# A change to a kernel

A Trainium2 kernel in raw Bass. Each change is traced through the code before it is run; then its result is given, and at the end why.

## The inputs

From the reference program:

~~~python
kernel_name = 'mk_macaron_d1_jaxref_r8_7b8864'
_drawn_inputs = setup_inputs
def setup_inputs(seed: int=0):
    np.random.seed(seed)
    _w = jnp.asarray
    def _L0_attn_setup():
        import jax, jax.numpy as jnp
        import numpy as np
        B, S, E, H, G = (2, 256, 256, 16, 4)
        D = E // H
        key = jax.random.key(seed)
        ks = jax.random.split(key, 7)
        scale = 1.0 / np.sqrt(E)
        x = jax.random.normal(ks[0], (B, S, E), dtype=jnp.float32)
        Wq = jax.random.normal(ks[1], (H, E, D), dtype=jnp.float32) * scale
        bq = jax.random.normal(ks[2], (H, D), dtype=jnp.float32) * 0.02
        Wk = jax.random.normal(ks[3], (G, E, D), dtype=jnp.float32) * scale
        bk = jax.random.normal(ks[4], (G, D), dtype=jnp.float32) * 0.02
        Wv = jax.random.normal(ks[5], (G, E, D), dtype=jnp.float32) * scale
        bv = jax.random.normal(ks[6], (G, D), dtype=jnp.float32) * 0.02
        return {'x': x, 'Wq': Wq, 'bq': bq, 'Wk': Wk, 'bk': bk, 'Wv': Wv, 'bv': bv}
    _L0_attn_in = _L0_attn_setup()
    def _L0_ffn_setup():
        import jax, jax.numpy as jnp
        import numpy as np
        H, I, E = (256, 512, 8)
        B, S = (2, 256)
        key = jax.random.key(seed)
        ks = jax.random.split(key, 5)
        scale = 0.02
        return {'hidden_states': jax.random.normal(ks[0], (B, S, H), dtype=jnp.float32), 'router_w': jax.random.normal(ks[1], (H, E), dtype=jnp.float32) * scale, 'gate_w': jax.random.normal(ks[2], (E, H, I), dtype=jnp.float32) * scale, 'up_w': jax.random.normal(ks[3], (E, H, I), dtype=jnp.float32) * scale, 'down_w': jax.random.normal(ks[4], (E, I, H), dtype=jnp.float32) * scale}
    _L0_ffn_in = _L0_ffn_setup()
    _d = {'L0_attn_x': _L0_attn_in['x'], 'L0_attn_Wq': _L0_attn_in['Wq'], 'L0_attn_bq': _L0_attn_in['bq'], 'L0_attn_Wk': _L0_attn_in['Wk'], 'L0_attn_bk': _L0_attn_in['bk'], 'L0_attn_Wv': _L0_attn_in['Wv'], 'L0_attn_bv': _L0_attn_in['bv'], 'L0_ffn_router_w': _L0_ffn_in['router_w'], 'L0_ffn_gate_w': _L0_ffn_in['gate_w'], 'L0_ffn_up_w': _L0_ffn_in['up_w'], 'L0_ffn_down_w': _L0_ffn_in['down_w']}
    _x0 = _d['L0_attn_x']
    _d['L0_attn_x'] = jax.random.normal(jax.random.fold_in(jax.random.key(seed), 1), (8, 256, 256), dtype=_x0.dtype)
    del _x0
    return _d
def setup_inputs(seed=0):
    import zlib
    import numpy as np
    out = dict(_drawn_inputs(seed))
    spreads = {}
    factors = {'L0_attn_bq': 8.0,
     'L0_attn_bk': 8.0,
     'L0_ffn_router_w': 4.376,
     'L0_ffn_gate_w': 4.08,
     'L0_ffn_up_w': 4.045,
     'L0_ffn_down_w': 4.043}
    for name, (base, spread) in spreads.items():
        noise = np.random.default_rng([zlib.crc32(name.encode()), seed]).standard_normal(out[name].shape)
        drawn = base * np.exp(spread * noise) if base else spread * noise
        out[name] = jnp.asarray(drawn.astype(out[name].dtype))
    for name, factor in factors.items():
        out[name] = (out[name] * factor).astype(out[name].dtype)
    return out
~~~

## The kernel

This version passes the check below. Parts that the changes do not touch are left out, as marked.

~~~python
from contextlib import ExitStack, nullcontext
import concourse.bass as bass
import numpy as np
from concourse import mybir
F32 = mybir.dt.float32
BF16 = mybir.dt.bfloat16
I32 = mybir.dt.int32
ALU = mybir.AluOpType
ACT = mybir.ActivationFunctionType
AX = mybir.AxisListType
P = 128
B, S, H = 8, 256, 256
T = B * S
NT = T // P
C = H // P
TB = S // P
NE, I = 8, 512
IC = I // P
NS = NT + NE - 1
WE = 3 * C * I
NH, NG, D = 16, 4, 16
HG = NH // NG
PAD = 2 * T
EPS = 1e-5
RSQRT_MAGIC = float(0x5F3759DF)
NEG = -1e30
Q_PART = (0, 0, 0, 2, 1, 1)
K_PART = (2, 1, 0, 0, 0, 1)
# ... lines 29 to 34 stand in the diff
CONST_N = sum(CONST.values())
CONSTB = {"identb": P, "before": P, "ones": P, "iota": P, "mask": HG * P}
CONSTB_AT = dict(zip(CONSTB, np.cumsum([0] + list(CONSTB.values())[:-1]).tolist()))
CONSTB_N = sum(CONSTB.values())
def split_partitions(a, n):
    (row, p), *cols = a.ap
    return bass.AP(a.tensor, a.offset, [[row * (p // n), n], [row, p // n], [1, int(np.prod([c for _, c in cols]))]])
def constants():
    p = np.arange(P)
    f = np.zeros((P, CONST_N), np.float32)
    b = np.zeros((P, CONSTB_N), np.float32)
    def put(a, at, name, v):
        v = np.asarray(v, np.float32).reshape(-1, np.asarray(v).shape[-1])
        a[:, at[name]:at[name] + v.shape[1]] = v
    put(f, CONST_AT, "ident", np.eye(P))
    put(f, CONST_AT, "c128", np.arange(NS + 1)[None] * P)
    put(f, CONST_AT, "desc", NE - np.arange(NE)[None])
    put(f, CONST_AT, "lower", (np.arange(NE)[None, :] < np.arange(NE)[:, None]).reshape(1, -1))
    put(f, CONST_AT, "jrow", np.arange(NS)[None])
    toks = np.zeros((P, NT, 2))
# ... lines 55 to 57 left out
    put(b, CONSTB_AT, "identb", np.eye(P))
# ... lines 59 to 61 left out
    put(b, CONSTB_AT, "mask", np.tile(np.where(p[None, :] > p[:, None], NEG, 0.0), (1, HG)))
    return f, b
def macaron(nc, x, wq, bq, wk, bk, wv, bv, router, gate, up, down, constf, constb, zrow,
            out):
    with ExitStack() as ctx:
        def sb(name, shape, dt=F32):
            return ctx.enter_context(nc.sbuf_tensor(name, shape, dt))
# ... lines 69 to 78 left out
        xn = sb("xn", [P, 2, TB, H])
        xnT = sb("xnT", [P, 2, C, S])
        xnr = sb("xnr", [P, TB, H])
        xnrT = sb("xnrT", [P, C, S])
        wr = sb("wr", [P, C, NE])
        wq_s = sb("wq_s", [P, C, NH * D])
        wk_s = sb("wk_s", [P, C, NG * D])
        wv_s = sb("wv_s", [P, C, NG * D])
        bq_s = sb("bq_s", [P, 2])
        bk_s = sb("bk_s", [NG * D, 1])
        bv_s = sb("bv_s", [P, NG * D])
# ... lines 90 to 94 left out
        hv = sb("hv", [P, NT], I32)
        rs = sb("rs", [P, NT], I32)
        nw = sb("nw", [P, NT])
        lg = sb("lg", [P, NT, NE])
        sg = sb("sg", [P, NT, NE])
        mx = sb("mx", [P, NT])
        eq = sb("eq", [P, NT, NE])
        pm = sb("pm", [P, NT])
        oh = sb("oh", [P, NT, NE], BF16)
        tot = sb("tot", [P, NE])
        tgt = sb("tgt", [P, NE, NT])
        ntl = sb("ntl", [P, NE])
        lw = sb("lw", [P, NE, NE])
        bt = sb("bt", [P, 3, NE])
        rk = sb("rk", [P, NT, NE])
        pos = sb("pos", [P, NT])
        eg = sb("eg", [1, NS, NE])
        ef = sb("ef", [1, 2, NS])
        eoff = sb("eoff", [1, NS + 1], I32)
# ... lines 114 to 120 stand in the diff
        R1 = sb("R1", [P, NT, P], BF16)
        J5 = sb("J5", [P, NT, 5, NS], BF16)
        sl = sb("sl", [P, 5, NS])
        tf = sb("tf", [P, 2, NS])
        sidx = sb("sidx", [P, NS], I32)
        gidx = sb("gidx", [P, NS], I32)
        mp2 = sb("mp2", [P, 2, NS])
        area = sb("area", [P, QB * (NH + NG) * S // 2])
        xn0 = area[:, 0:NT * H].rearrange("p (t f) -> p t f", t=NT)
        lgT = area[0:NE, NT * H:NT * H + T]
        def part(at, *shape):
            n = int(np.prod(shape))
            names = "abc"[:len(shape)]
            v = area[:, at:at + n]
            if len(shape) > 1:
                v = v.rearrange(f"p ({' '.join(names)}) -> p {' '.join(names)}",
                                **dict(zip(names, shape)))
            return v, at + n
        xg, used = part(0, XG, 2 * H)
        xT, used = part(used, 2, C, P)
        sil, used = part(used, 2, I)
        hh, used = part(used, 2, I)
        hT, used = part(used, 2, IC, P)
# ... lines 144 to 153 stand in the diff
        V = sb("V", [P, VB, TB, NG, 2 * D])
        mxa = sb("mxa", [P, 2, TB, NH])
        nmx = sb("nmx", [P, TB, NH], BF16)
        mT = sb("mT", [NH, S], BF16)
        fin = sb("fin", [1, 2])
        PT = sb("PT", [P, 2, 3 * 512])
        OT = sb("OT", [P, 2, S])
        rc = sb("rc", [P, TB, HG])
        at = sb("at", [P, TB, HG * D])
        bank = [ctx.enter_context(nc.psum_tensor(f"bank{i}", [P, 512], F32)) for i in range(8)]
        bankm = bank[6][:, 0:P].bitcast(BF16)
        def cst(name):
            return cf[:, CONST_AT[name]:CONST_AT[name] + CONST[name]]
        def cstb(name):
            return cb[:, CONSTB_AT[name]:CONSTB_AT[name] + CONSTB[name]]
        ident, identb = cst("ident"), cstb("identb")
        rsf = rs[:].bitcast(F32)
        s_x = [sem(f"s_x{b}") for b in range(B)]
        s_cst = sem("s_cst")
# ... lines 173 to 175 left out
        s_const = sem("s_const")
        dve = sem("dve")
        pool = sem("pool")
        s_st = [sem(f"s_st{k}") for k in range(3)]
        s_rs = [sem(f"s_rs{k}") for k in range(3)]
        s_xn = [sem(f"s_xn{k}") for k in range(3)]
        s_xp = [sem(f"s_xp{k}") for k in range(3)]
        s_xs = [sem(f"s_xs{k}") for k in range(3)]
# ... lines 184 to 213 left out
        a_q32 = sem("a_q32")
        a_k32 = sem("a_k32")
        a_v = sem("a_v")
        a_qh = sem("a_qh")
        a_qr = sem("a_qr")
        a_qm = sem("a_qm")
        a_ql = sem("a_ql")
        a_qs = [sem(f"a_qs{i}") for i in range(QB)]
        a_a = sem("a_a")
        a_am = sem("a_am")
        a_nm = sem("a_nm")
        a_mp = sem("a_mp")
        a_ms = sem("a_ms")
        a_mq = [sem(f"a_mq{i}") for i in range(QB)]
        a_st = sem("a_st")
        a_e = sem("a_e")
        a_pm = sem("a_pm")
        a_o = sem("a_o")
        a_os = sem("a_os")
        a_ot = sem("a_ot")
# ... lines 234 to 240 stand in the diff
        def ln_sums(k, t, seen):
            if t % TB == 0:
                nc.vector.wait_ge((s_x, s_x2)[k][t // TB], 16)
            nc.vector.bn_stats(bn[:, t, :], xt[:, t, :]).then_inc(dve, 1)
            seen[0] += 1
        def ln_stats(k, i, seen):
            t0, t1 = tiles(k, i)
            nc.vector.wait_ge(dve, seen[0])
            for t in range(t0, t1):
                nc.vector.bn_aggr(mv[:, t, :], bn[:, t, :]).then_inc(dve, 1)
            seen[0] += t1 - t0
            nc.vector.wait_ge(dve, seen[0])
            link(nc.vector.tensor_scalar(ve[:, t0:t1], mv[:, t0:t1, 1], EPS, None, ALU.add), seen)
            link(nc.vector.tensor_scalar(hv[:, t0:t1], ve[:, t0:t1].bitcast(I32), 1, None,
                                         ALU.arith_shift_right), seen)
            nc.vector.tensor_scalar(rs[:, t0:t1], hv[:, t0:t1], -1.0, RSQRT_MAGIC,
                                    ALU.mult, ALU.add).then_inc(s_st[k], 1)
        def link(ins, seen):
            seen[0] += 1
# ... lines 260 to 268 left out
        def newton(v, r, n, done, seen):
# ... lines 270 to 276 left out
            last.then_inc(done, 1)
        def newton_dve(v, r, n, done, seen, k=0, beside=()):
# ... lines 279 to 295 left out
            last.then_inc(done, 1)
        def ln_newton(k, i, seen):
            t0, t1 = tiles(k, i)
            v, r, n = ve[:, t0:t1], rsf[:, t0:t1], nw[:, t0:t1]
            (nc.gpsimd if i else nc.vector).wait_ge(s_st[k], i + 1)
            if i:
                newton(v, r, n, s_rs[k], seen)
            else:
                newton_dve(v, r, n, s_rs[k], seen, k, range(*tiles(k, 1)))
        def of_round(a, b):
            a = a.rearrange("p (b t) -> p b t", t=TB)
# ... lines 307 to 310 left out
        def round_tiles(b):
            return ([TB * (b - 1) + i for i in range(TB)] if b >= 1 else []) + \
                   ([TB * (b + 5) + i for i in range(TB)] if b + 5 < B else [])
        def round_stats_next(b, seen):
            nc.vector.wait_ge(s_x2[b + 5], 16)
            for t in range(TB * (b + 5), TB * (b + 6)):
                mark(nc.vector.bn_stats(bn[:, t, :], xt[:, t, :]), seen)
        def round_stats_done(b, seen):
            nc.vector.wait_ge(a_x3, NG * b)
            for t in range(TB * (b - 1), TB * b):
                mark(nc.vector.bn_stats(bn[:, t, :], xt[:, t, :]), seen)
        def round_aggr(b, seen):
            nc.vector.wait_ge(dve, seen[0])
            for t in round_tiles(b):
                mark(nc.vector.bn_aggr(mv[:, t, :], bn[:, t, :]), seen)
        def round_eps(b, seen):
            nc.vector.wait_ge(dve, seen[0])
            mark(nc.vector.tensor_scalar(of_round(ve[:], b), of_round(mv[:, :, 1], b), EPS, None, ALU.add), seen)
        def round_half(b, seen):
            nc.vector.wait_ge(dve, seen[0])
            mark(nc.vector.tensor_scalar(of_round(hv[:], b), of_round(ve[:].bitcast(I32), b), 1, None,
                                         ALU.arith_shift_right), seen)
        def round_guess(b, seen):
            nc.vector.wait_ge(dve, seen[0])
            nc.vector.tensor_scalar(of_round(rs[:], b), of_round(hv[:], b), -1.0, RSQRT_MAGIC,
                                    ALU.mult, ALU.add).then_inc(s_st[2], 1)
        def round_newton(b, seen):
            eng, steps = (nc.vector, newton_dve) if b == B else (nc.gpsimd, newton)
# ... lines 339 to 345 stand in the diff
            if k == 1 and b >= 2:
                eng.wait_ge(s_xp[k], b - 1)
            if k == 2 and b >= 1:
                eng.wait_ge(s_row[1], 32 * b)
                eng.wait_ge(s_xp[k], b)
            for i in which:
                t = TB * b + i
                eng.tensor_scalar(dst[:, i, :], xt[:, t, :], mv[:, t, 0:1], rsf[:, t:t + 1],
                                        ALU.subtract, ALU.mult).then_inc(s_xn[k], 1)
        def ln_transpose(k, b, ps):
            src = (xn0[:, TB * b:TB * b + TB], xn[:, b % 2], xnr[:])[k]
            nc.tensor.wait_ge(s_xn[k], TB * (b + 1))
            o = ps[:].rearrange("p (c s) -> p c s", c=C)
            for i in range(TB):
                for c in range(C):
                    last = nc.tensor.transpose(o[:, c, i * P:(i + 1) * P],
                                               src[:, i, c * P:(c + 1) * P], ident)
            last.then_inc(s_xp[k], 1)
        def ln_evacuate(k, b, ps):
            nc.scalar.wait_ge(s_xp[k], b + 1)
            dst = xnT[:, b % 2] if k < 2 else xnrT[:]
            nc.scalar.copy(dst, ps[:].rearrange("p (c s) -> p c s", c=C)).then_inc(s_xs[k], 1)
        def logits(b, ps):
            src = xnrT[:]
            nc.tensor.wait_ge(s_xs[2], b + 1)
            for i in range(TB):
# ... lines 372 to 375 left out
        def logits_rows(b):
            nc.tensor.wait_ge(s_xs[0], b + 1)
            if b >= 2:
                nc.tensor.wait_ge(s_lt, b - 1)
            for c in range(C):
                last = nc.tensor.matmul(bank[4 + b % 2][0:NE, 0:S], wr[:, c, :], xnT[:, b % 2, c, :],
                                        start=(c == 0), stop=(c == C - 1))
            last.then_inc(s_lr, 1)
        def logits_rows_copy(b):
            nc.scalar.wait_ge(s_lr, b + 1)
            nc.scalar.copy(lgT[:, S * b:S * b + S], bank[4 + b % 2][0:NE, 0:S]).then_inc(s_lt, 1)
# ... lines 387 to 392 left out
        def logits_copy(b, ps):
            nc.vector.wait_ge(s_lp[1], b + 1)
            nc.vector.tensor_copy(lg[:, TB * b:TB * b + TB, :],
                                  ps[:, 0:TB * NE].rearrange("p (t e) -> p t e", e=NE)).then_inc(s_ls[1], 1)
        def rows_written(eng, l):
            eng.wait_ge(s_row[l], 16 * (l + 1) * B)
        def write_rows(eng, l, b):
            k = 2 * l
            src = xn0[:, TB * b:TB * b + TB] if k == 0 else xnr[:]
            dst = (lnrows, rows)[l][S * b:S * b + S, :].rearrange("(t p) f -> p t f", p=P)
            eng.wait_ge(s_xn[k], TB * (b + 1))
            if l == 1:
                eng.dma_start(dst[:, :, 0:H], xt[:, TB * b:TB * b + TB, :]).then_inc(s_row[l], 16)
            eng.dma_start(dst[:, :, l * H:l * H + H], src).then_inc(s_row[l], 16)
        def slot_values(eng, l, t):
            h = NT // 2
            return eng.tensor_tensor(J5[:, t:t + h], J[:, t:t + h, :].unsqueeze(2).to_broadcast([P, h, 5, NS]),
                                     vals[:, t:t + h, :].unsqueeze(3).to_broadcast([P, h, 5, NS]), ALU.mult)
# ... lines 411 to 414 left out
        def route_dve(l, seen):
# ... lines 416 to 427 left out
            link(v.tensor_tensor(mr[:], mx[:], mh[:, :, 0], ALU.subtract), seen)
# ... lines 429 to 432 left out
            v.tensor_tensor(vals[:, :, 4], mr[:], mh[:, :, 1], ALU.subtract).then_inc(s_va[l], 1)
# ... lines 434 to 458 left out
            v.tensor_tensor(J[:], jt[:].unsqueeze(2).to_broadcast([P, NT, NS]),
                            cst("jrow").unsqueeze(1).to_broadcast([P, NT, NS]),
                            ALU.is_equal).then_inc(s_jj[l], 1)
            h = NT // 2
            for t in (0, h):
                v.tensor_tensor(R1[:, t:t + h, :], cstb("iota").unsqueeze(1).to_broadcast([P, h, P]),
# ... lines 465 to 468 left out
            link(v.tensor_tensor(eg[:], bt[0:1, 1, :].unsqueeze(1).to_broadcast([1, NS, NE]),
                                 cst("jrow")[0:1, :].unsqueeze(2).to_broadcast([1, NS, NE]), ALU.is_le), seen)
# ... lines 471 to 474 left out
            v.tensor_copy(eoff[:, 0:NS], ef[:, 1, :]).then_inc(s_ix[l], 1)
            v.tensor_copy(eoff[:, NS:NS + 1], bt[0:1, 1, NE - 1:NE]).then_inc(s_ix[l], 1)
            v.wait_ge(s_sl[l], 1)
            link(v.tensor_copy(sl[:], bank[5][:, 0:5 * NS].rearrange("p (k j) -> p k j", k=5)), seen)
# ... lines 479 to 488 left out
        def route_pe(l):
# ... lines 490 to 492 left out
            pe.matmul(bank[4][:, 0:P], cstb("before"), o2, start=True, stop=False)
            for s in range(1, NT):
                pe.matmul(bank[4][:, s * NE:P], cstb("ones"), o2[:, 0:P - s * NE],
                          start=False, stop=(s == NT - 1))
            for t in range(NT):
                last = pe.matmul(bank[4][:, P:P + NE], cstb("ones"), oh[:, t, :],
                                 start=(t == 0), stop=(t == NT - 1))
            last.then_inc(s_rk[l], 1)
            for t in range(NT):
# ... lines 502 to 506 left out
                last = pe.matmul(bank[5][:, 0:5 * NS], R1[:, t, :],
                                 J5[:, t].rearrange("p k j -> p (k j)"), start=(t == 0), stop=(t == NT - 1))
            last.then_inc(s_sl[l], 1)
        def tiles_used(eng, l):
            eng.wait_ge(s_ix[l], 4)
            return eng.value_load(eoff[0:1, NS:NS + 1], min_val=NT, max_val=NS)
        def if_tile(eng, used, j):
            return nullcontext() if j < NT else eng.If(used > j)
        def ffn_steps(eng, used, step, last_step):
            for j in range(NS):
                if j > NT - 1:
                    with eng.If(used == j):
                        last_step(j)
                with if_tile(eng, used, j):
                    step(j)
            with eng.If(used == NS):
                last_step(NS)
        def gather_from(table, dst, j, done):
            nc.gpsimd.indirect_dma_start(
                dst, None, table, bass.IndirectOffsetOnAxis(ap=gidx[:, bass.ds(j, 1)], axis=0)).then_inc(done, 16)
# ... lines 527 to 537 left out
        def scattered(used, l):
            p = nc.gpsimd
            for j in range(NT - OB, NS):
# ... lines 541 to 544 left out
        def ffn_pool(l):
# ... lines 546 to 554 left out
            for j in range(1, NS + 1):
# ... lines 556 to 559 left out
                if n < NS:
# ... lines 561 to 589 left out
        def ffn_gate_up(l, j, off):
# ... lines 591 to 595 left out
            for m, done in ((0, f_gp), (1, f_up)):
# ... lines 597 to 600 left out
                last.then_inc(done[l], 1)
# ... lines 602 to 611 left out
        def ffn_pe(l):
# ... lines 613 to 617 left out
            def step(j):
# ... lines 619 to 624 left out
                else:
                    ffn_transpose_hidden(l, j - 1)
                    if j + 1 < NS:
                        ffn_transpose(l, j + 1)
                ffn_gate_up(l, j, offs[j])
                for n in ([j + 1] if j + 1 < NT else []) + ([j + NS - NT + 1] if NT <= j + NS - NT + 1 < NS
# ... lines 631 to 642 left out
        def ffn_act(l):
            a = nc.scalar
            def copy_hidden(n):
# ... lines 646 to 648 left out
                a.copy(hT[:, n % 2], bank[4][:].rearrange("p (i s) -> p i s", i=IC)).then_inc(f_hs[l], 1)
# ... lines 650 to 657 left out
        def ffn_dve(l):
# ... lines 659 to 673 left out
            def step(j):
                if j == 0:
                    copy_tile(0)
                if j + 1 < NS:
# ... lines 678 to 686 left out
        def a_proj_q(b, ps=bank[7]):
            pe = nc.tensor
            pe.wait_ge(s_xs[1], b + 1)
            for m in range(2):
                for c in range(C):
                    last = pe.matmul(ps[:, m * S:(m + 1) * S], wq_s[:, c, m * P:(m + 1) * P],
                                     xnT[:, b % 2, c, :], start=(c == 0), stop=(c == C - 1))
            last.then_inc(a_q, 1)
        def a_proj_kv(b, ps=bank[6]):
            pe = nc.tensor
            for c in range(C):
                pe.matmul(ps[0:NG * D, 0:S], wk_s[:, c, :], xnT[:, b % 2, c, :],
                          start=(c == 0), stop=(c == C - 1))
            for i in range(TB):
                for c in range(C):
                    last = pe.matmul(ps[:, S + i * NG * D:S + (i + 1) * NG * D],
                                     xnT[:, b % 2, c, i * P:(i + 1) * P], wv_s[:, c, :],
                                     start=(c == 0), stop=(c == C - 1))
            last.then_inc(a_kv, 1)
        def a_split_act(b, ps=bank[7]):
            a = nc.scalar
            a.wait_ge(a_q, b + 1)
            if b >= 1:
                a.wait_ge(a_qr, 2 * b)
            for m in range(2):
                last = a.activation(q32[:, m, :], ps[:, m * S:(m + 1) * S], ACT.Identity,
                                    bias=bq_s[:, m:m + 1])
# ... lines 714 to 765 stand in the diff
            use = b // QB
            return 16 * (len(Q_PART) + len(K_PART)) * (use + 1) + 16 * use
        def a_max_row(sp, b):
            r = b % QB
            sp.wait_ge(a_ms, b + 1)
            sp.dma_start(Qs[KROWS:KROWS + 1, r].rearrange("o h s -> o (h s)"), mT[:]).then_inc(a_mq[r], 16)
        def a_max_pe(m, u):
            pe = nc.tensor
            b, g = divmod(m, NG)
            r = b % QB
            if g == 0 and u == 0:
                pe.wait_ge(a_qs[r], stacks_written(b))
            n = 3 * m + u
            if n >= 2:
                pe.wait_ge(a_am, n - 1)
            o = bank[3 + n % 2]
            if u == 0:
                for h in range(HG):
                    pe.matmul(o[:, h * P:(h + 1) * P], Qs[:, r, HG * g + h, 0:P],
                              Ks[:, r, g, 0:P], start=(h == 0), stop=False)
                last = pe.matmul(o[:], identb, cstb("mask"), start=False, stop=True)
            else:
                for h in range(2):
                    pe.matmul(o[:, h * S:(h + 1) * S], Qs[:, r, HG * g + 2 * (u - 1) + h, P:S],
                              Ks[:, r, g, :], start=(h == 0), stop=False)
                last = pe.matmul(o[:].rearrange("p (h k) -> p h k", h=2)[:, :, P:S], identb,
                                 cstb("mask")[:, 0:2 * P].rearrange("p (h k) -> p h k", h=2),
# ... lines 793 to 813 left out
        def a_neg_pe(b):
            pe = nc.tensor
            pe.wait_ge(a_nm, b + 1)
            for i in range(TB):
                last = pe.transpose(bankm[0:NH, i * P:(i + 1) * P], nmx[:, i, :], identb)
            last.then_inc(a_mp, 1)
        def a_neg_copy(b):
            v = nc.vector
            v.wait_ge(a_mp, b + 1)
            if b >= 1:
                v.wait_ge(a_mq[(b - 1) % QB], 16 * ((b - 1) // QB + 1))
            v.tensor_copy(mT[:], bankm[0:NH, 0:S]).then_inc(a_ms, 1)
        def a_scores(n, u):
            pe = nc.tensor
            b, g = divmod(n, NG)
            r = b % QB
            if g == 0 and u == 0:
                pe.wait_ge(a_mq[r], 16 * (b // QB + 1))
# ... lines 832 to 837 left out
            else:
                rhs = Qs[:, r, HG * g:HG * g + HG, P:S]
# ... lines 840 to 842 left out
        def a_exp(n, u):
# ... lines 844 to 847 left out
            a.activation(PT[:, n % 2, u * 512:(u + 1) * 512], bank[u][:], ACT.Exp,
                         scale=D ** -0.5).then_inc(a_e, 1)
# ... lines 850 to 856 left out
        def a_values(n):
# ... lines 858 to 860 left out
            pe.wait_ge(a_v, b + 1)
            if n >= 1:
                pe.wait_ge(a_os, n)
            c0 = (n % 2) * S
            for h in range(HG):
                pe.matmul(bank[5][32 * h:32 * h + 32, c0:c0 + S], V[:, b % VB, 0, g, :],
                          PT[:, n % 2, h * S:(h + 1) * S], start=True, stop=False, tile_position=(0, 32 * h))
            for h in range(HG):
                last = pe.matmul(bank[5][32 * h:32 * h + 32, c0 + P:c0 + S], V[:, b % VB, 1, g, :],
# ... lines 870 to 872 left out
        def a_values_copy(n):
# ... lines 874 to 877 left out
            a.copy(OT[:, n % 2, :], bank[5][:, (n % 2) * S:(n % 2) * S + S]).then_inc(a_os, 1)
        def a_heads_pe(n):
# ... lines 880 to 883 left out
            for i in range(TB):
                last = pe.transpose(bank[7][:, i * P:(i + 1) * P], OT[:, n % 2, i * P:(i + 1) * P], ident)
            last.then_inc(a_ot, 1)
        heads = bank[7][:, 0:S].rearrange("p (t h d) -> p t h d", t=TB, h=HG)
        def a_heads_sum(n, seen):
            nc.vector.wait_ge(a_ot, n + 1)
            mark(nc.vector.reciprocal(rc[:], heads[:, :, :, D]), seen)
        def a_heads_div(n, seen):
            nc.vector.wait_ge(dve, seen[0])
            mark(nc.vector.tensor_tensor(at[:].rearrange("p t (h d) -> p t h d", h=HG), heads[:, :, :, 0:D],
                                         rc[:].unsqueeze(3).to_broadcast([P, TB, HG, D]), ALU.mult), seen)
        def a_heads_add(n, seen):
            b, g = divmod(n, NG)
            nc.vector.wait_ge(dve, seen[0])
            xs = xt[:, TB * b:TB * b + TB, HG * D * g:HG * D * (g + 1)]
            nc.vector.tensor_tensor(xs, xs, at[:], ALU.add).then_inc(a_x3, 1)
        PRO_T = (bank[6], bank[0], bank[6], bank[6])
        PRO_Q = (bank[7], bank[1], bank[7])
        PRO_KV = (bank[5], bank[2], bank[5])
        @block.sync
        def _(sp):
            for b in range(B):
                sp.dma_start(xt[:, TB * b:TB * b + TB, :],
                             x[S * b:S * b + S, :].rearrange("(t p) f -> p t f", p=P)).then_inc(s_x[b], 16)
            def load_expert(e):
                w = W[:, e * WE:(e + 1) * WE]
                for m, src in enumerate((gate[e], up[e])):
                    sp.dma_start(w[:, m * C * I:(m + 1) * C * I].rearrange("p (c n) -> p c n", c=C),
                                 src.rearrange("(c p) n -> p c n", p=P)).then_inc(s_w[e // EARLY], 16)
                sp.dma_start(w[:, 2 * C * I:].rearrange("p (i n) -> p i n", i=IC),
                             down[e].rearrange("(i p) n -> p i n", p=P)).then_inc(s_w[e // EARLY], 16)
            load_expert(0)
            for b in range(B):
                write_rows(sp, 0, b)
            for e in range(1, EARLY):
                load_expert(e)
            for e in range(EARLY, NE):
                sp.wait_ge(s_pace, 2 * (e - EARLY) + 1)
                load_expert(e)
            for dst, src in ((wq_s[:], wq.rearrange("(c p) e -> p c e", p=P)),
                             (wk_s[:], wk.rearrange("(c p) e -> p c e", p=P)),
                             (wv_s[:], wv.rearrange("(c p) e -> p c e", p=P)),
                             (bq_s[:], bq), (bk_s[:], bk), (bv_s[:], bv)):
                sp.dma_start(dst, src).then_inc(s_aw, 16)
            sp.wait_ge(s_fin[0], 1)
            rows_written(sp, 0)
# ... lines 930 to 938 stand in the diff
                if b + 3 < B:
                    a_stack(sp, b + 3)
        @block.gpsimd
        def _(p):
            seen = [0]
            nc.gpsimd.memset(V[:], 0.0).then_inc(s_const, 1)
            p.wait_ge(s_const, 1)
            nc.gpsimd.memset(V[:, :, :, :, D:D + 1], 1.0).then_inc(s_const, 1)
            p.wait_ge(s_const, 2)
            for i in range(1, len(LN_GROUPS[0])):
                ln_newton(0, i, seen)
            p.wait_ge(s_rs[0], len(LN_GROUPS[0]))
            nc.gpsimd.memset(area[KROWS:P, area_ffn:], 0.0).then_inc(s_const, 1)
            p.wait_ge(s_const, 3)
# ... lines 953 to 962 stand in the diff
                    a_mask(n + 1)
                b, g = divmod(n, NG)
                if g < TB and b + 4 < B:
                    ln_apply(1, b + 4, p, (g,))
                if g == 3:
                    round_newton(b, seen)
            ffn_pool(1)
        @block.scalar
        def _(a):
            for dst, src in ((cf[:], constf), (wr[:], router.rearrange("(c p) e -> p c e", p=P)),
                             (cb[:], constb)):
                a.dma_start(dst, src).then_inc(s_cst, 16)
            for b in range(B):
                if b >= 2:
                    a.wait_ge(s_lr, b - 1)
                ln_evacuate(0, b, bank[6 + b % 2])
                if b >= 1:
                    logits_rows_copy(b - 1)
# ... lines 981 to 994 stand in the diff
                b, g = divmod(n, NG)
                more = n + 1 < NG * B
                prep = b + 3 < B
                if more:
                    a_exp(n + 1, 0)
                if prep and g == 1:
                    a_split_act2(b + 3)
                if prep and g == 2:
                    a_split_act3(b + 3)
                if more:
                    a_exp(n + 1, 1)
                    a_exp(n + 1, 2)
                if g == 2 and b >= 2:
                    ln_evacuate(2, b - 2, bank[6])
                    write_rows(a, 1, b - 2)
                a_values_copy(n)
                if prep and g == 0:
                    a_split_act(b + 3)
                if g == 3 and b + 4 < B:
                    ln_evacuate(1, b + 4, bank[6])
            ln_evacuate(2, B - 2, bank[6])
            write_rows(a, 1, B - 2)
            ln_evacuate(2, B - 1, bank[6])
# ... lines 1018 to 1021 left out
        def _(v):
            seen = [0]
            for t in range(*tiles(0, 0)):
                ln_sums(0, t, seen)
            ln_stats(0, 0, seen)
            ln_newton(0, 0, seen)
            for i in range(1, len(LN_GROUPS[0]) + 1):
                if i < len(LN_GROUPS[0]):
                    ln_stats(0, i, seen)
                for b in range(*LN_GROUPS[0][i - 1]):
                    ln_apply(0, b)
                if i + 1 < len(LN_GROUPS[0]):
                    for t in range(*tiles(0, i + 1)):
                        ln_sums(0, t, seen)
            v.wait_ge(s_lp[0], 1)
            v.tensor_copy(lg[:], bank[4][:, 0:NT * NE].rearrange("p (t e) -> p t e", e=NE)).then_inc(s_ls[0], B)
            v.wait_ge(s_cst, 16 * 3)
            route_dve(0, seen)
            ffn_dve(0)
            for t in range(*tiles(1, 0)):
# ... lines 1042 to 1070 stand in the diff
                more = m < NG * B
                prep = b + 3 < B
                if g == 1 and prep:
                    a_split_dve(b + 3)
                if n >= 2:
                    a_heads_sum(n - 2, seen)
                if more:
                    a_max_dve(m, 0)
                if n >= 2:
                    a_heads_div(n - 2, seen)
                if g == 2 and b >= 1:
                    round_stats_done(b, seen)
                if g == 1 and b + 1 < B:
                    a_neg_copy(b + 1)
                if g == 3 and b >= 2:
                    logits_copy(b - 2, bank[6])
                if n >= 2:
                    a_heads_add(n - 2, seen)
                if more:
                    a_max_dve(m, 1)
                if g == 2:
                    round_aggr(b, seen)
                if g == 1 and prep:
                    a_split_dve2(b + 3)
                if g == 2 and prep:
                    a_split_dve3(b + 3)
# ... lines 1097 to 1106 left out
                if g == 0 and b >= 2:
                    ln_apply(2, b - 2)
                if g == 2:
                    round_guess(b, seen)
            for n in (NG * B - 2, NG * B - 1):
                if n == NG * B - 1:
                    ln_apply(2, B - 2)
# ... lines 1114 to 1122 left out
            logits_copy(B - 2, bank[6])
            ln_apply(2, B - 1)
            logits_copy(B - 1, bank[6])
            route_dve(1, seen)
            ffn_dve(1)
        @block.tensor
        def _(pe):
            pe.wait_ge(s_cst, 16 * 3)
            for b in range(B):
                if b >= 2:
                    pe.wait_ge(s_xs[0], b - 1)
                ln_transpose(0, b, bank[6 + b % 2])
                if b >= 1:
                    logits_rows(b - 1)
            logits_rows(B - 1)
            logits_turn()
            pe.wait_ge(s_ls[0], B)
            route_pe(0)
            pe.wait_ge(s_w[0], 48 * EARLY)
# ... lines 1142 to 1166 stand in the diff
            for u in range(3):
                a_scores(0, u)
            for n in range(NG * B):
                b, g = divmod(n, NG)
                m = n + NG + 3
                if n + 1 < NG * B:
                    a_scores(n + 1, 0)
                if m < NG * B:
                    a_max_pe(m, 0)
                if n + 1 < NG * B:
                    a_scores(n + 1, 1)
                if g == 1:
                    if b >= 3:
                        pe.wait_ge(s_ls[1], b - 2)
                    pe.wait_ge(a_v, min(b + 4, B))
                    pe.wait_ge(a_k32, min(b + 4, B))
                    if b + 1 < B:
                        a_neg_pe(b + 1)
                if g == 2 and b >= 2:
# ... lines 1186 to 1188 left out
                    ln_transpose(2, b - 2, bank[6])
# ... lines 1190 to 1198 left out
                if g == 0 and b + 3 < B:
                    if n >= 2:
                        pe.wait_ge(a_x3, n - 1)
                    a_proj_q(b + 3)
                    a_proj_kv(b + 3)
                if n >= 1:
                    pe.wait_ge(a_q32, min(b + 4, B))
                    a_heads_pe(n - 1)
                if g == 3 and b + 4 < B:
# ... lines 1208 to 1210 left out
                    ln_transpose(1, b + 4, bank[6])
            a_heads_pe(NG * B - 1)
            pe.wait_ge(s_ls[1], B - 2)
            ln_transpose(2, B - 2, bank[6])
            logits(B - 2, bank[6])
            pe.wait_ge(s_ls[1], B - 1)
            ln_transpose(2, B - 1, bank[6])
# ... lines 1218 to 1221 left out
def kernel(**inputs):
# ... lines 1223 to 1228 left out
    wq = a["L0_attn_Wq"].reshape(NH // 2, 2, H, D).transpose(2, 1, 3, 0).reshape(H, -1)
    bq = a["L0_attn_bq"].reshape(NH // 2, 2, D).transpose(1, 2, 0).reshape(2, P)
    arrays = {
# ... lines 1232 to 1235 left out
        "bk": np.ascontiguousarray(a["L0_attn_bk"].T).reshape(NG * D, 1),
        "wv": by_head(a["L0_attn_Wv"]),
        "bv": np.ascontiguousarray(np.broadcast_to(a["L0_attn_bv"].reshape(1, -1), (P, NG * D))),
# ... lines 1239 to 1241 left out
        "zrow": np.zeros((1, NH * S), ml_dtypes.bfloat16),
# ... lines 1243 to 1249 left out
    return r.results[0]["out"].reshape(B, S, H)
~~~

## The check

Each version is built for the chip and then run in the instruction-level simulator with its race detector on. The run must end, and the outputs must be finite and agree with the reference within bounds. A version can fail by a data race, a semaphore race, a deadlock, NaN or inf, wrong values, a read of memory that it has not written, or a refusal by the build. The simulator fills memory that was never written with NaN and refuses most reads of bytes that still belong to an earlier tile.

## Change 1, to the kernel above

~~~diff
--- before.py
+++ after.py
@@ -29,6 +29,7 @@
 KROWS = len(Q_PART) * D
 LATE = 9
 EARLY = NE // 2
+WARM = 12
 XG, OB, QB, VB = 4, 4, 3, 4
 CONST = {"ident": P, "c128": NS + 1, "desc": NE, "lower": NE * NE, "jrow": NS, "toks": NT * 2}
 CONST_AT = dict(zip(CONST, np.cumsum([0] + list(CONST.values())[:-1]).tolist()))
@@ -114,7 +115,7 @@
         ip = sb("ip", [P, 3, NT], I32)
         jt = sb("jt", [P, NT])
         rb = sb("rb", [P, NT], BF16)
-        J = sb("J", [P, NT, NS])
+        J = sb("J", [P, NT, NS], BF16)
         vals = sb("vals", [P, NT, 5])
         mh = sb("mh", [P, NT, 2], BF16)
         mr = sb("mr", [P, NT])
@@ -144,10 +145,11 @@
         ob, area_ffn = part(used, OB, H)
         q32 = sb("q32", [P, 2, S])
         qr = sb("qr", [P, 2, S])
-        qp = sb("qp", [P, 3, 2, S], BF16)
+        qp = sb("qp", [P, 2, 3, 2, S], BF16)
         k32 = sb("k32", [NG * D, S])
         kr = sb("kr", [NG * D, S])
-        kp = sb("kp", [NG * D, 3, S], BF16)
+        kp = J5[0:NG * D].rearrange("p t k j -> p (t k j)")[:, 0:2 * 3 * S].rearrange(
+            "p (r k s) -> p r k s", r=2, k=3)
         half = QB * NH * S // 2
         Qs = area[:, 0:half].bitcast(BF16).rearrange("p (r h s) -> p r h s", r=QB, h=NH)
         Ks = area[:, half:].bitcast(BF16).rearrange("p (r h s) -> p r h s", r=QB, h=NG)
@@ -234,7 +236,7 @@
         a_x3 = sem("a_x3")
         s_fin = [sem(f"s_fin{l}") for l in range(2)]
         block = ctx.enter_context(nc.Block())
-        LN_GROUPS = (((0, 1), (1, 3), (3, 5), (5, B)), ((0, 1), (1, 3), (3, 5)))
+        LN_GROUPS = (((0, 1), (1, 3), (3, 5), (5, B)), ((0, 1), (1, 4), (4, 5)))
         def tiles(k, i):
             b0, b1 = LN_GROUPS[k][i]
             return TB * b0, TB * b1
@@ -339,7 +341,7 @@
             eng.wait_ge(s_st[2], b + 1)
             steps(of_round(ve[:], b), of_round(rsf, b), of_round(nw[:], b), s_rs[2], seen)
         def ln_apply(k, b, eng=nc.vector, which=range(TB)):
-            done, n = ((s_rs[0], 1 + (b >= 1) + (b >= 3) + (b >= 5)), (s_rs[1], 1 + (b >= 1) + (b >= 3)) if b < 5 else (s_rs[2], b - 4),
+            done, n = ((s_rs[0], 1 + (b >= 1) + (b >= 3) + (b >= 5)), (s_rs[1], 1 + (b >= 1) + (b >= 4)) if b < 5 else (s_rs[2], b - 4),
                        (s_rs[2], b + 2))[k]
             eng.wait_ge(done, n)
             dst = (xn0[:, TB * b:TB * b + TB], xn[:, b % 2], xnr[:])[k]
@@ -714,52 +716,54 @@
             last.then_inc(a_q32, 1)
         def a_split_act2(b):
             a = nc.scalar
-            if b >= 1:
-                a.wait_ge(a_qs[(b - 1) % QB], stacks_written(b - 1))
+            if b >= 2:
+                a.wait_ge(a_qs[(b - 2) % QB], stacks_written(b - 2))
             a.wait_ge(a_q32, b + 1)
-            a.copy(qp[:, 0], q32[:]).then_inc(a_qh, 1)
+            a.copy(qp[:, b % 2, 0], q32[:]).then_inc(a_qh, 1)
             a.wait_ge(a_k32, b + 1)
-            a.copy(kp[:, 0], k32[:]).then_inc(a_qh, 1)
+            a.copy(kp[:, b % 2, 0], k32[:]).then_inc(a_qh, 1)
         def a_split_act3(b):
             a = nc.scalar
             a.wait_ge(a_qr, 2 * b + 1)
-            a.copy(qp[:, 1], qr[:]).then_inc(a_qm, 1)
+            a.copy(qp[:, b % 2, 1], qr[:]).then_inc(a_qm, 1)
             a.wait_ge(a_qr, 2 * b + 2)
-            a.copy(kp[:, 1], kr[:]).then_inc(a_qm, 1)
+            a.copy(kp[:, b % 2, 1], kr[:]).then_inc(a_qm, 1)
         def a_split_dve(b, ps=bank[6]):
             v = nc.vector
             v.wait_ge(a_kv, b + 1)
+            if b >= 1:
+                v.wait_ge(a_qr, 2 * b)
             v.tensor_scalar(k32[:], ps[0:NG * D, 0:S], bk_s[:], None, ALU.add).then_inc(a_k32, 1)
             v.tensor_tensor(V[:, b % VB, :, :, 0:D],
                             ps[:, S:S + TB * NG * D].rearrange("p (t g d) -> p t g d", t=TB, g=NG),
                             bv_s[:].rearrange("p (g d) -> p g d", g=NG).unsqueeze(1).to_broadcast([P, TB, NG, D]),
                             ALU.add).then_inc(a_v, 1)
-        def a_split_dve2(b):
-            v = nc.vector
+        def a_split_dve2(b, v=nc.vector):
             v.wait_ge(a_qh, 2 * b + 1)
-            v.tensor_tensor(qr[:], q32[:], qp[:, 0], ALU.subtract).then_inc(a_qr, 1)
+            if b >= 1:
+                v.wait_ge(a_ql, 2 * b)
+            v.tensor_tensor(qr[:], q32[:], qp[:, b % 2, 0], ALU.subtract).then_inc(a_qr, 1)
             v.wait_ge(a_qh, 2 * b + 2)
-            v.tensor_tensor(kr[:], k32[:], kp[:, 0], ALU.subtract).then_inc(a_qr, 1)
-        def a_split_dve3(b):
-            v = nc.vector
+            v.tensor_tensor(kr[:], k32[:], kp[:, b % 2, 0], ALU.subtract).then_inc(a_qr, 1)
+        def a_split_dve3(b, v=nc.vector):
             v.wait_ge(a_qm, 2 * b + 1)
-            v.tensor_tensor(qp[:, 2], qr[:], qp[:, 1], ALU.subtract).then_inc(a_ql, 1)
+            v.tensor_tensor(qp[:, b % 2, 2], qr[:], qp[:, b % 2, 1], ALU.subtract).then_inc(a_ql, 1)
             v.wait_ge(a_qm, 2 * b + 2)
-            v.tensor_tensor(kp[:, 2], kr[:], kp[:, 1], ALU.subtract).then_inc(a_ql, 1)
-        def a_stack(sp, b):
+            v.tensor_tensor(kp[:, b % 2, 2], kr[:], kp[:, b % 2, 1], ALU.subtract).then_inc(a_ql, 1)
+        def a_stack(sp, b, parts=range(3)):
             r = b % QB
-            if b >= QB:
+            if b >= QB and 0 in parts:
                 sp.wait_ge(a_st, 3 * NG * (b - QB + 1))
                 sp.dma_start(Qs[KROWS:KROWS + 1, r], zrow.rearrange("o (h s) -> o h s", h=NH)).then_inc(a_qs[r], 16)
-            for part in range(3):
+            for part in parts:
                 ready = (a_qh, a_qm, a_ql)[part]
                 sp.wait_ge(ready, 2 * b + 1)
-                third = qp[:, part].rearrange("p m s -> p (m s)")
+                third = qp[:, b % 2, part].rearrange("p m s -> p (m s)")
                 for k in [k for k, q in enumerate(Q_PART) if q == part]:
                     sp.dma_start(Qs[k * D:k * D + D, r].rearrange("d h s -> d (h s)"),
                                  third).then_inc(a_qs[r], 16)
                 sp.wait_ge(ready, 2 * b + 2)
-                third = kp[:, part]
+                third = kp[:, b % 2, part]
                 for k in [k for k, q in enumerate(K_PART) if q == part]:
                     sp.dma_start(Ks[k * D:k * D + D, r].rearrange("d g s -> d (g s)"), third).then_inc(a_qs[r], 16)
         def stacks_written(b):
@@ -930,9 +934,11 @@
             for b in range(B):
                 sp.dma_start(xt[:, TB * b:TB * b + TB, :],
                              x2d[S * b:S * b + S, :].rearrange("(t p) f -> p t f", p=P)).then_inc(s_x2[b], 16)
-            for b in range(3):
-                a_stack(sp, b)
+            a_stack(sp, 0)
+            a_stack(sp, 1)
+            a_stack(sp, 2, (0, 1))
             a_max_row(sp, 0)
+            a_stack(sp, 2, (2,))
             for b in range(B):
                 if b + 1 < B:
                     a_max_row(sp, b + 1)
@@ -953,10 +959,15 @@
             nc.gpsimd.memset(Ks[KROWS:KROWS + 1], 1.0).then_inc(s_const, 1)
             p.wait_ge(s_const, 4)
             ffn_pool(0)
-            for i in range(1, len(LN_GROUPS[1])):
-                ln_newton(1, i, seen)
-            p.wait_ge(s_rs[1], len(LN_GROUPS[1]))
             nc.gpsimd.memset(area[KROWS:P, 0:area_ffn], 0.0).then_inc(s_const, 1)
+            p.wait_ge(s_const, 5)
+            ln_newton(1, 1, seen)
+            ln_apply(1, 2, p)
+            a_split_dve2(1, p)
+            a_split_dve3(1, p)
+            a_split_dve2(2, p)
+            a_split_dve3(2, p)
+            ln_newton(1, 2, seen)
             a_mask(0)
             for n in range(NG * B):
                 if n + 1 < NG * B:
@@ -981,14 +992,12 @@
             logits_rows_copy(B - 1)
             route_act(0)
             ffn_act(0)
-            ln_evacuate(1, 0, PRO_T[0])
-            ln_evacuate(1, 1, PRO_T[1])
             for b in range(3):
+                ln_evacuate(1, b, PRO_T[b])
                 a_split_act(b, PRO_Q[b])
                 a_split_act2(b)
-                if b < 2:
-                    ln_evacuate(1, b + 2, PRO_T[b + 2])
                 a_split_act3(b)
+            ln_evacuate(1, 3, PRO_T[3])
             for u in range(3):
                 a_exp(0, u)
             for n in range(NG * B):
@@ -1042,29 +1051,28 @@
                 ln_sums(1, t, seen)
             ln_stats(1, 0, seen)
             ln_newton(1, 0, seen)
+            ln_apply(1, 0)
             ln_stats(1, 1, seen)
-            ln_apply(1, 0)
+            v.wait_ge(s_const, 4)
             for t in range(*tiles(1, 2)):
                 ln_sums(1, t, seen)
+            a_split_dve(0, PRO_KV[0])
+            a_split_dve2(0)
+            ln_apply(1, 1)
+            a_split_dve3(0)
             ln_stats(1, 2, seen)
-            ln_apply(1, 1)
-            v.wait_ge(s_const, 4)
-            for b in range(2):
-                a_split_dve(b, PRO_KV[b])
-                ln_apply(1, b + 2)
-                a_split_dve2(b)
-                a_split_dve3(b)
-            a_split_dve(2, PRO_KV[2])
+            a_split_dve(1, PRO_KV[1])
             for m in range(NG + 3):
                 for u in range(3):
                     a_max_dve(m, u)
                     if m == NG and u == 0:
                         a_neg_copy(0)
                 if m == 1:
-                    a_split_dve2(2)
+                    a_split_dve(2, PRO_KV[2])
+                if m == 2:
+                    ln_apply(1, 3)
                 if m == 3:
                     a_neg_dve(0)
-                    a_split_dve3(2)
             for n in range(NG * B):
                 b, g = divmod(n, NG)
                 m = n + NG + 3
@@ -1142,25 +1150,28 @@
             ffn_pe(0)
             pe.wait_ge(s_aw, 16 * 6)
             pe.wait_ge(s_fin[0], 1)
-            ln_transpose(1, 0, PRO_T[0])
-            ln_transpose(1, 1, PRO_T[1])
-            for b in range(3):
-                if b == 2:
-                    pe.wait_ge(a_q32, 1)
-                    pe.wait_ge(a_v, 1)
-                    pe.wait_ge(a_k32, 1)
+            pe.wait_ge(s_st[1], 1)
+            for i in range(WARM):
+                pe.matmul(bank[3][:], identb, cstb("mask"), start=True, stop=True)
+            for b in range(2):
+                ln_transpose(1, b, PRO_T[b])
                 a_proj_q(b, PRO_Q[b])
                 a_proj_kv(b, PRO_KV[b])
-                if b < 2:
-                    if b == 0:
-                        pe.wait_ge(s_xs[1], 1)
-                    else:
-                        pe.wait_ge(s_xs[1], 3)
-                    ln_transpose(1, b + 2, PRO_T[b + 2])
             pe.wait_ge(s_const, 5)
             for m in range(NG + 3):
                 for u in range(3):
                     a_max_pe(m, u)
+                if m == 0:
+                    ln_transpose(1, 2, PRO_T[2])
+                if m == 1:
+                    pe.wait_ge(a_q32, 1)
+                    pe.wait_ge(a_v, 1)
+                    pe.wait_ge(a_k32, 1)
+                    a_proj_q(2, PRO_Q[2])
+                    a_proj_kv(2, PRO_KV[2])
+                if m == 2:
+                    pe.wait_ge(s_xs[1], 3)
+                    ln_transpose(1, 3, PRO_T[3])
                 if m == NG - 1:
                     pe.wait_ge(s_xs[1], 4)
                     a_neg_pe(0)
~~~

### Trace

1. The diff, in order:
   - `WARM = 12`.
   - `J` becomes bf16.
   - `qp` is doubled, and `kp` becomes a doubled view of `J5`.
   - Layer-norm group 1 of set 1 becomes batches 1 to 3, and `ln_apply` gets the matching `s_rs[1]` counts.
   - The split functions index `b % 2`, with waits on `a_qs`, `a_qr` and `a_ql` changed and an engine argument added.
   - `a_stack` gets `parts`, and SP issues part 2 of stack 2 after `a_max_row(sp, 0)`.
   - Pool memsets `area` earlier, then runs `ln_apply(1, 2, p)` and the dve2/dve3 splits of 1 and 2.
   - The ACT, DVE and PE prologues are reordered (`s_xn[1]`, `s_xp[1]`, `a_q32`, `a_kv`), and PE gets warm matmuls into bank 3.

2. Does the `kp` view fit? `J5` has 16*5*23 = 1840 bf16 per partition, and the view needs 2*3*256 = 1536 on partitions 0 to 63. Layer 0 uses `J5` in `route_pe(0)`, before `ffn_act(0)` can finish. Layer 1 refills it after attention, when PE has consumed every stack. The view closes. `J` holds only 0 and 1 from `is_equal` against small integers, exact in bf16.

3. Are `qp` and `kp` reused too early? `a_split_act2(b)` waits `a_qs[(b - 2) % QB]` at `stacks_written(b - 2)`, the last user of slot b%2. For b=2 that is 192; for b=5 it is 192*2+16 = 400. Could stack b+1, on the same semaphore, increment early? Its zrow DMA follows stack b on SP, and stack b waits on `a_qh` from `a_split_act2(b)`. Closed.

4. The old b-1 wait also protected `qr` and `kr`. Now `a_split_dve2(b)` waits `a_ql` >= 2b, so dve3(b-1) is done, and dve3 itself waited for ACT's `a_qm`. `a_split_dve(b)` waits `a_qr` >= 2b before writing `k32`. For b=1 the values are 2 and 2; for b=3 they are 6 and 6. Every overwrite follows its readers.

5. Two engines now increment `a_qr` and `a_ql`. DVE gives 1 and 2 for b=0. Pool adds nothing until it has seen `a_ql` >= 2, which follows both `a_qr` increments. DVE returns for b=3 only after `a_ql` >= 6. These are serial. The Pool operands are all SBUF, so the PSUM prohibition does not apply.

6. The early memset of `area[KROWS:P, 0:area_ffn]` follows `ffn_pool(0)`. Its closing lines are left out, but SP's `s_fin[0]` wait requires the scattered output to be complete before `x2d` is read, and the last `ob` depends on the last hidden reads. `area_ffn` is 2048+512+1024+1024+1024+1024 = 6656. Row 96 of Qs is written later, through `a_ms`, after PE has seen `s_const` 5. Nothing on the printed lines opens here.

7. `s_rs[1]`: DVE gives 1, and Pool gives 2 and 3. Pool's newton(1,1) waits `s_st[1]` >= 2, and DVE increments that only after its own newton and `ln_apply(1, 0)`. `ln_apply` of batches 1, 2 and 3 needs 2, and batch 4 needs 3. That agrees with groups (0,1), (1,4), (4,5). `newton_dve` takes `beside`, now six tiles; its body is left out, so no finding rests on it.

8. `s_xn[1]`: which increments can meet each PE wait? `ln_transpose` has `nc.tensor.wait_ge(s_xn[k], TB * (b + 1))`: 2 for batch 0, 4 for batch 1, 6 for batch 2. `ln_apply` increments by one per tile, without regard to engine. The writers are now DVE for 0 and 1, Pool for 2, and DVE for 3.

9. Is Pool's batch 2 held behind DVE's batch 1?
   - Pool runs `p.wait_ge(s_const, 5)`, then `ln_newton(1, 1, seen)` with `s_st[1]` >= 2.
   - `ln_apply(1, 2, p)` waits `s_rs[1]` >= 2.
   - The buffer guard `eng.wait_ge(s_xp[k], b - 1)` is `s_xp[1]` >= 1.
   - That guard proves only that PE transposed batch 0, freeing `xn[:, 0]`.

   DVE, after `ln_stats(1, 1)`, still has the sums of tiles 8 and 9, `a_split_dve(0)` and `a_split_dve2(0)` to run before `ln_apply(1, 1)`. Those splits wait on `a_kv` and on ACT's `a_qh`. No line makes Pool wait for DVE's batch 1.

10. Following the counts: DVE batch 0 gives 2. Pool batch 2 may add 2 at once, reaching 4. PE in `ln_transpose(1, 1, PRO_T[1])` waits for 4 and proceeds, although `xn[:, 1]` may have no write from DVE, or half of one. Equally, DVE's two increments may meet that wait first. Different increments can meet one wait, and the read of `xn[:, 1]` is then unordered with DVE's write. The same count serves batch 2: its wait of 6 needs all of 0, 1 and 2, because DVE's batch 3 comes at m==2, after PE's transpose 2 at m==0. Only the wait of 4 is broken.

11. Could the old order have had this? Formerly batches 0 to 3 were all DVE's and Pool began at 4, whose `s_xp[1]` >= 3 wait follows PE's wait for 6. The new guard of 1 leaves no such chain.

12. The remaining prologue is checked for a cycle. SP sends stack 1 before stack 2, so the `a_qs[1]` that PE needs at m=4 arrives. ACT's evacuation of batch 3 needs `a_qr` 6 from Pool, which needs projection 2 at m==1 and DVE's `k32` of batch 2. No cycle appears. The warm matmuls use bank 3 with start=True, before `a_max_pe` on the same queue, and nobody reads them.

13. Ranking: the flaw is the `s_xn[1]` >= 4 wait, reachable by Pool's batch-2 increments without DVE's batch 1. The missing order exists on every schedule, while stale or NaN values would need the bad timing. The forecast is a semaphore race reported first, with a data race on `xn[:, 1]` as the neighbouring form.

Verdict before the run: it fails with a semaphore race (chance of passing: 4 in 100).

### Result

The version failed with a data race.

~~~text
RaceCondition: Single-core race (core 0)
WRITE(xn) without proper synchronization with prior op READ(xn) which is PE instruction #421, but this WRITE is only synchronized with PE instructions through #420.
Prior Instruction I-6449 :  PE Matmult wait:S[s_xn1]>=4 out=[dt.float32@bank0_set:[[512, 128], [1, 128]]] in=[dt.float32@cf_set:[[279, 128], [1, 128]], dt.float32@xn_set+512:[[1024, 128], [1, 128]]] start_tensor_calc=True stop_tensor_calc=True is_transpose=True tile_size=(128, 128) tile_position=(0, 0) 
Current Instruction I-2985 : DVE TensorScalarPtr wait:S[s_rs1]>=2 out=[dt.float32@xn_set+512:[[1024, 128], [1, 256]]] in=[dt.float32@xt_set+512:[[4096, 128], [1, 256]], dt.float32@mv_set+4:[[32, 128], [1, 1]], dt.float32@rs_set+2:[[16, 128], [1, 1]]] op0=AluOpType.subtract reverse0=False op1=AluOpType.mult reverse1=False apply_transpose=False is_tensor_scalar_addr=False is_scalar_tensor_tensor=False is_tensor_tensor_scan=False negate_second_output=False  update:S[s_xn1]++1
~~~

## Trying a fix

Steps 9 and 10 found it: PE #421's `s_xn1>=4` belongs to `ln_transpose(1, 1)`, and DVE's unordered write at `xn_set+512`, `xt_set+512` is batch 1's first tile. Pool's batch 2 must wait for four counts; in `ln_apply` the same line also guards Pool's batch 4.

~~~diff
--- before.py
+++ after.py
@@ -347,4 +347,5 @@
             dst = (xn0[:, TB * b:TB * b + TB], xn[:, b % 2], xnr[:])[k]
             if k == 1 and b >= 2:
+                eng.wait_ge(s_xn[k], TB * b)
                 eng.wait_ge(s_xp[k], b - 1)
             if k == 2 and b >= 1:
~~~

Pool's batch 2 now waits for `s_xn[1]` at 4, so its increments follow DVE's batch 1 and PE's wait can be met by nothing else. DVE's batch 3 waits for 6 and Pool's batch 4 for 8, all produced earlier. `ln_apply(1, 1)` needs only Pool's newton, which precedes the new wait, so no cycle appears. The left-out `newton_dve` body, with six tiles beside it, remains the main risk. Chance of passing: 84 in 100.

The patched version passed the check.

The pass confirms that ordering Pool's batch 2 behind DVE's batch 1 cures the fault; the patched version was not run on a chip. It gives up that overlap, and for batch 3 the wait repeats order that `a_kv` already gives. "Needs only Pool's newton" is loose: `a_split_dve(0)` and `a_split_dve2(0)` also precede `ln_apply(1, 1)`, needing PE and ACT. The `newton_dve` risk was a guess at left-out lines and did not show. The wait could also stand in Pool's prologue.

## Why change 1 failed

For a wait for at least a count, an increment that it did not count is safe if ordered after the wait, or after the increments that it counted. DVE's program order supplied the second while DVE wrote batches 0 to 3; the patch supplies it across engines.

A chip could be harmed too: engines run independently and are ordered only by semaphores, as the Trainium skill's architecture page says, so PE could transpose batch 1 rows not yet written.

The trace in hindsight. Steps 8 to 10 reached the cause; the wrong forecast is in step 13, which ranked "a semaphore race reported first" above the data race. Step 10 had already named a schedule in which PE reads before DVE writes, and the simulator executed such an order.

What would have pointed to it: after `ln_stats(1, 1)`, Pool's path to `ln_apply(1, 2, p)` needs neither projection 0 nor ACT's split, while DVE must first do two `ln_sums`, `a_split_dve(0)`, which needs projection 0 on PE, and `a_split_dve2(0)`, which needs ACT's `a_qh`. Step 13's "bad timing" was the timing of the simulated run.

Step 6 argued the memset's safety from SP's `s_fin[0]` wait, which does not order Pool; program order after `ffn_pool(0)` is what Pool has, and whether that covers the other engines' reads of `area` rests on left-out lines.

Step 11's reason does not hold. The guard is `b - 1` for every batch, so batch 4's wait for 3 follows PE's wait for 6 just as batch 2's wait for 1 follows PE's wait for 2. The wait that batch 4's increments could meet is the one for 8, and the printed lines do not show what kept Pool behind DVE's batch 3 in the old order.

To carry over. When part of a series of increments on one counting semaphore moves to another engine, check, for each wait that the new engine's increments could meet without being counted by it, that they are ordered after the wait or after the increments that it counts. If they are not, the version is faulty whichever engine's path is shorter; comparing the paths only helps to forecast the report, since a consumer released early is a data race on the buffer or a read of memory not yet written.
